# A change to a kernel

A Trainium2 kernel in raw Bass. Each change is traced through the code before it is run; then its result is given, and at the end why.

## The inputs

From the reference program:

~~~python
kernel_name = 'mk_gnn_preln_d2_gnn_r64_7dc5a7'
_drawn_inputs = setup_inputs
def setup_inputs(seed: int=0):
    np.random.seed(seed)
    _w = jnp.asarray
    def _rec_inputs():
        import jax
        import jax.numpy as jnp
        _gk = jax.random.key(seed)
        x = -0.0009044 + 1 * jax.random.normal(jax.random.fold_in(_gk, 1), (100000, 32), jnp.float32)
        src = jax.random.randint(jax.random.fold_in(_gk, 2), (50000,), 0, 100000, jnp.int32)
        dst = jax.random.randint(jax.random.fold_in(_gk, 3), (50000,), 0, 100000, jnp.int32)
        _o = jnp.argsort(dst, stable=True)
        src = src[_o]
        dst = dst[_o]
        edge_attr_32 = 0.000196303 + 1.00016 * jax.random.normal(jax.random.fold_in(_gk, 12), (50000, 32), jnp.float32)
        return (x, src, dst, edge_attr_32)
    x, src, dst, edge_attr_32 = _rec_inputs()
    def _L0_gnn_setup():
        import jax, jax.numpy as jnp
        import numpy as np
        N_NODES = 50000
        N_EDGES = 12500
        X_DIM = 32
        E_DIM = 32
        HID = 64
        OUT = 32
        key = jax.random.key(seed)
        ks = jax.random.split(key, 6)
        x = jax.random.normal(ks[0], (N_NODES, X_DIM), dtype=jnp.float32)
        edge_index = jax.random.randint(ks[1], (2, N_EDGES), 0, N_NODES, dtype=jnp.int64)
        edge_attr = jax.random.normal(ks[2], (N_EDGES, E_DIM), dtype=jnp.float32)
        in_dim = 2 * X_DIM + E_DIM
        W1 = jax.random.normal(ks[3], (in_dim, HID), dtype=jnp.float32) * (1.0 / np.sqrt(in_dim))
        b1 = jnp.zeros((HID,), dtype=jnp.float32)
        W2 = jax.random.normal(ks[4], (HID, OUT), dtype=jnp.float32) * (1.0 / np.sqrt(HID))
        b2 = jnp.zeros((OUT,), dtype=jnp.float32)
        return {'x': x, 'edge_index': edge_index, 'edge_attr': edge_attr, 'W1': W1, 'b1': b1, 'W2': W2, 'b2': b2}
    _L0_gnn_all = _L0_gnn_setup()
    _L0_gnn_in = {k: v for k, v in _L0_gnn_all.items() if k in ('W1', 'b1', 'W2', 'b2')}
    del _L0_gnn_all
    def _L1_gnn_setup():
        import jax, jax.numpy as jnp
        import numpy as np
        N_NODES = 100000
        N_EDGES = 25000
        D_FEAT = 32
        key = jax.random.key(seed)
        k1, k2, k3 = jax.random.split(key, 3)
        h = jax.random.normal(k1, (N_NODES, D_FEAT), dtype=jnp.float32)
        src = jax.random.randint(k2, (N_EDGES,), 0, N_NODES, dtype=jnp.int64)
        dst = jax.random.randint(k3, (N_EDGES,), 0, N_NODES, dtype=jnp.int64)
        return {'h': h, 'src': src, 'dst': dst}
    _L1_gnn_all = _L1_gnn_setup()
    _L1_gnn_in = {k: v for k, v in _L1_gnn_all.items() if k in ()}
    del _L1_gnn_all
    return {'x': x, 'src': src, 'dst': dst, 'edge_attr_32': edge_attr_32, 'L0_gnn_W1': _L0_gnn_in['W1'], 'L0_gnn_b1': _L0_gnn_in['b1'], 'L0_gnn_W2': _L0_gnn_in['W2'], 'L0_gnn_b2': _L0_gnn_in['b2']}
def setup_inputs(seed=0):
    import zlib
    import numpy as np
    out = dict(_drawn_inputs(seed))
    spreads = {'L0_gnn_b1': (0.0, 0.505), 'L0_gnn_b2': (0.0, 0.293)}
    factors = {}
    for name, (base, spread) in spreads.items():
        noise = np.random.default_rng([zlib.crc32(name.encode()), seed]).standard_normal(out[name].shape)
        drawn = base * np.exp(spread * noise) if base else spread * noise
        out[name] = jnp.asarray(drawn.astype(out[name].dtype))
    for name, factor in factors.items():
        out[name] = (out[name] * factor).astype(out[name].dtype)
    return out
~~~

## The kernel

This version passes the check below. Parts that the changes do not touch are left out, as marked.

~~~python
from contextlib import ExitStack
import concourse.bass as bass
from concourse import mybir
F32 = mybir.dt.float32
BF16 = mybir.dt.bfloat16
I32 = mybir.dt.int32
ALU = mybir.AluOpType
ACT = mybir.ActivationFunctionType
AX_X = mybir.AxisListType.X
P = 128
EPS = 1e-05
BIG = 3.0e38
OUTSIDE = 1 << 17
RE = 512
NB = 8
BE = NB * P
TILE = 2 * P
SHIFT = 8
HALF = 4
SLOTS = 2
def first(i):
    return isinstance(i, int) and i == 0
def used(eng, signal, count):
    if not first(count):
        eng.wait_ge(signal, count)
def gnn_kernel(nc, x, src, dst, edge_attr, W1, b1, W2, b2, out):
    N, D = x.shape
    E = src.shape[0]
    IN, HID = W1.shape
    G = 2 * -(-E // BE)
    FULL = E // RE
    TAIL = E - FULL * RE
    C = G * RE // P
    CR = RE // P
    J = C // NB
    NT = -(-N // TILE)
    W = HALF - 1
    LASTP = (N - (NT - 1) * TILE) // 2
    LT = NT - 1 - (J - 1) * NB
    STEPS = 2 * J * NB
    M = STEPS // NB
    SJ = -(-STEPS // P)
    NX = (J - 1) // 4
    FK = (E - (J - 1) * BE) // P
    RK = E - (J - 1) * BE - FK * P
    TURNS = (J + 1) // 2
# ... lines 47 to 49 left out
    masks = nc.dram_tensor("segment_masks", (G, RE), F32, kind="Internal").ap()
    ends_dram = nc.dram_tensor("chunk_ends", (G, CR), F32, kind="Internal").ap()
    steps_dram = nc.dram_tensor("merge_steps", (2, SJ * P), I32, kind="Internal").ap()
    x2 = nc.dram_tensor("x_after_layer_0", (N, D), F32, kind="Internal").ap()
    xsrc = nc.dram_tensor("x_at_src", (J, P, NB, D), F32, kind="Internal").ap()
    with ExitStack() as ctx:
        def sb(name, shape, dt=F32):
            return ctx.enter_context(nc.sbuf_tensor(name, shape, dt))
        def sem(name):
            return ctx.enter_context(nc.semaphore(name))
        def sems(name, n=SLOTS):
            return [sem(f"{name}{u}") for u in range(n)]
        nodes = sb("nodes", [P, (C + W) * 2 * (D + 1)])
# ... lines 63 to 65 left out
        ident = sb("ident", [P, P])
# ... lines 67 to 70 left out
        w2_sb = sb("w2_sb", [HID + 1, D])
# ... lines 72 to 77 left out
        SLOT_T, PREV, TILES, CHUNKS, SLOT_C, WORDS = 0, NB, NB + 4, 2 * NB + 4, 3 * NB + 4, 4 * NB + 4
# ... lines 79 to 81 left out
        def piece(k, dt=F32):
            v = flat[0:G, k * RE:(k + 1) * RE]
            return v if dt == F32 else v.bitcast(dt)
# ... lines 85 to 87 left out
        before = flat[:, o:o + SJ * C].rearrange("p (j c) -> p j c", c=C)
# ... lines 89 to 106 left out
        o += 5 * SJ
        ab_i = flat[:, o:o + 2 * SJ].bitcast(I32).rearrange("p (w j) -> p w j", w=2)
        o += 2 * SJ
        assert o <= C * (D + 1)
        idx_now = sb("idx_now", [P, SLOTS, NB], I32)
        xs = sb("xs", [P, SLOTS, NB, D])
        row_now = sb("row_now", [P, SLOTS, NB, D])
        last_now = sb("last_now", [P, SLOTS, NB], I32)
        pick = sb("pick", [P, 2, HALF, 2, P])
        shared = [sb(f"shared{k}", [P, BE]) for k in range(3)]
        pick_bf = shared[2][:, :].bitcast(BF16).rearrange("p (f q h n) -> p f q h n", f=2, q=HALF, h=2)
        R2 = 2 * NB
        dc = shared[0][:, 0:R2 * D].rearrange("p (r d) -> p r d", d=D)
        dq = shared[0][:, R2 * D:2 * R2 * D].rearrange("p (r d) -> p r d", d=D)
        dy = [shared[1][:, u * R2 * D:(u + 1) * R2 * D].rearrange("p (r d) -> p r d", d=D) for u in range(2)]
        dstat = sb("dstat", [P, 4, R2])
        xb = sb("xb", [P, NB, D])
        cen = sb("cen", [P, 2, NB, D])
        sq = sb("sq", [P, 2, NB, D])
        st = sb("st", [P, 4, 2, NB])
        feats = sb("feats", [P, NB, IN])
        featT = shared[0][0:IN, :]
        hidT = shared[1][0:HID + 1, :]
        pen_sb = shared[2][0:D, :]
        picks_flat = pick[:, :, :, :, :].rearrange("p f q h n -> p (f q h n)")
        maxT = picks_flat[0:D, 0:BE]
        tmp = picks_flat[:, BE:BE + NB * D].rearrange("p (k d) -> p k d", d=D)
        carry = sb("carry", [D, 1])
        cen2, sq2 = cen[:, 0], sq[:, 0]
        st2 = st[:, :, 0, :]
        x2n = [shared[2][:, u * R2 * D:(u + 1) * R2 * D].rearrange("p (r d) -> p r d", d=D) for u in range(2)]
        banks = [ctx.enter_context(nc.psum_tensor(f"banks{k}", [P, BE], F32)) for k in range(3)]
        edge_bank = ctx.enter_context(nc.psum_tensor("edge_bank", [P, RE], F32))
        featT_ps, hidT_ps, msgT_ps = banks[0][0:IN, :], banks[1][0:HID, :], banks[2][0:D, :]
# ... lines 141 to 144 left out
        edge_ps = edge_bank[:, 0:NB * D].rearrange("p (k d) -> p k d", d=D)
# ... lines 146 to 155 left out
        idx_copied, gathered, xs_stored = sems("idx_copied"), sems("gathered"), sems("xs_stored")
        x_in = sem("x_in")
        pick_ready, pickT_ready, pickT_copied, spread = (sems(n) for n in (
            "pick_ready", "pickT_ready", "pickT_copied", "spread"))
        added = sems("added")
        d_summed, d_centred, d_squared, d_var, d_std, d_recip, d_h, d_ready = (sem(n) for n in (
            "d_summed", "d_centred", "d_squared", "d_var", "d_std", "d_recip", "d_h", "d_ready"))
        dense_stored = sem("dense_stored")
        xb_in, attr_in, pen_in = sem("xb_in"), sem("attr_in"), sem("pen_in")
        ones_set = sem("ones_set")
        summed, centred_s, centred_d, squared, var_ready, std_ready, recip_ready, feats_ready = (sem(n) for n in (
            "summed", "centred_s", "centred_d", "squared", "var_ready", "std_ready", "recip_ready", "feats_ready"))
        featT_ready, featT_copied, hidden_ready, hidden_copied, msg_ready = (sem(n) for n in (
            "featT_ready", "featT_copied", "hidden_ready", "hidden_copied", "msg_ready"))
        scanned, carried, segmax_ready, cand_ready = (sem(n) for n in (
            "scanned", "carried", "segmax_ready", "cand_ready"))
# ... lines 172 to 181 left out
        pool_held, pe_held, sp_held = sem("pool_held"), sem("pe_held"), sem("sp_held")
        block = ctx.enter_context(nc.Block())
        def pairs(eng, turn):
            turn(0, SLOTS)
            with eng.Fori(1, TURNS - 1) as i:
                turn(i, SLOTS)
            turn(TURNS - 1, 1)
        def node_rows(t, j):
            return t[j * NB * TILE:(j + 1) * NB * TILE, :].rearrange("(t p h) d -> p t h d", p=P, h=2)
# ... lines 191 to 194 left out
        attr = edge_attr[0:(J - 1) * BE, :].rearrange("(j k p) d -> j p k d", p=P, k=NB)
        def copy_nodes(eng, dram, dram4, tiles, j, done, load):
            def move(s, d):
                (eng.dma_start(s, d) if load else eng.dma_start(d, s)).then_inc(done, 16)
            if isinstance(j, int) and j == J - 1:
                move(tiles[:, 0:LT], dram[n0:n1, :].rearrange("(t p h) d -> p t h d", p=P, h=2))
                move(tiles[0:LASTP, LT], dram[n1:N, :].rearrange("(p h) d -> p h d", h=2))
            else:
                move(tiles, dram4[j])
        def rows(v):
            return v.rearrange("(g e) -> g e", e=RE)
        def one(v):
            return v.rearrange("(g e) -> g e", g=1)
        def step_words(eng, i, at, n, top=C - 1):
            row = steps[0:1, :, :].rearrange("a m w -> a (m w)")
            row = row[:, i * WORDS + at:i * WORDS + at + n] if isinstance(i, int) else row[:, bass.ds(i * WORDS + at, n)]
            _, v = nc.values_load_multi_w_load_instructions(
                row, engines=(eng.engine,), min_val=0, max_val=top,
                skip_runtime_bounds_check_because="the table was clamped to these bounds")
            return v
        @block.sync
        def _(sp):
            sp.wait_ge(padded, 4)
            sp.dma_start(src_rows[0:FULL, :], rows(src[0:FULL * RE])).then_inc(lists_in, 16)
            sp.dma_start(src_rows[FULL:G, 0:TAIL], one(src[FULL * RE:E])).then_inc(lists_in, 16)
            sp.dma_start(dst_rows[0:FULL, :], rows(dst[0:FULL * RE])).then_inc(lists_in, 16)
            sp.dma_start(dst_rows[FULL:G, 0:TAIL], one(dst[FULL * RE:E])).then_inc(lists_in, 16)
            sp.dma_start(next_rows[0:FULL, :], rows(dst[1:FULL * RE + 1])).then_inc(lists_in, 16)
            sp.dma_start(next_rows[FULL:G, 0:TAIL - 1], one(dst[FULL * RE + 1:E])).then_inc(lists_in, 16)
            sp.dma_start(prev_rows[0:1, 1:RE], one(dst[0:RE - 1])).then_inc(lists_in, 16)
            sp.dma_start(prev_rows[1:FULL, :], rows(dst[RE - 1:FULL * RE - 1])).then_inc(lists_in, 16)
            sp.dma_start(prev_rows[FULL:G, 0:TAIL], one(dst[FULL * RE - 1:E - 1])).then_inc(lists_in, 16)
            def load_x(j):
                used(sp, x_in, 16 * j)
                if isinstance(j, int) and j == J - 1:
                    sp.wait_ge(x_pad, 1)
                sp.sem_inc(sp_held, 1)
                copy_nodes(sp, x, node_x, xn[:, J * NB - NB:J * NB] if isinstance(j, int) and j == J - 1
                           else xn[:, bass.ds(j * NB, NB)], j, x_in, True)
            def store_src(i, u):
                sp.wait_ge(gathered[u], 16 * NB * (i + 1))
                sp.sem_inc(sp_held, 1)
                sp.dma_start(xsrc[i * SLOTS + u], xs[:, u]).then_inc(xs_stored[u], 16)
            def early(i):
                for u in range(SLOTS):
                    load_x(4 * i + 2 * u)
                    load_x(4 * i + 2 * u + 1)
                    store_src(i, u)
# ... lines 243 to 245 left out
            load_x(J - 1)
            with sp.Fori(NX, TURNS - 1) as i:
                for u in range(SLOTS):
                    store_src(i, u)
            store_src(TURNS - 1, 0)
            sp.wait_ge(masks_out, 16)
            sp.wait_ge(pickT_ready[0], M)
            sp.wait_ge(pickT_ready[1], M)
            def load_edges(i, n):
                for u in range(n):
                    j = i * SLOTS + u
                    sp.wait_ge(xs_stored[u], 16 * (i + 1))
                    sp.sem_inc(sp_held, 1)
                    used(sp, centred_s, j)
                    sp.sem_inc(sp_held, 1)
                    sp.dma_start(xb[:, :, :], xsrc[j]).then_inc(xb_in, 16)
                    used(sp, scanned, j)
                    sp.sem_inc(sp_held, 1)
                    sp.dma_start(pen_sb.rearrange("d (g e) -> d g e", e=RE),
                                 masks[2 * J - 2:2 * J, :].partition_broadcast(D) if isinstance(j, int) and j == J - 1
                                 else masks[bass.ds(j * 2, 2), :].partition_broadcast(D)).then_inc(pen_in, 16)
                    used(sp, featT_ready, j)
                    sp.sem_inc(sp_held, 1)
                    if isinstance(j, int) and j == J - 1:
                        sp.dma_start(feats[:, 0:FK, 2 * D:IN],
                                     edge_attr[j * BE:j * BE + FK * P, :].rearrange("(k p) d -> p k d", p=P)
                                     ).then_inc(attr_in, 16)
                        sp.dma_start(feats[0:RK, FK, 2 * D:IN], edge_attr[j * BE + FK * P:E, :]).then_inc(attr_in, 16)
                    else:
                        sp.dma_start(feats[:, :, 2 * D:IN], attr[j]).then_inc(attr_in, 16)
            pairs(sp, load_edges)
            sp.wait_ge(gathered2[0], 16 * NB * TURNS)
            sp.wait_ge(scanned, J)
            def load_x2(i, n):
                for u in range(n):
                    used(sp, final_ready[u], i)
                    sp.sem_inc(sp_held, 1)
                    copy_nodes(sp, x2, node_2, x2n[u].rearrange("p (t h) d -> p t h d", h=2), i * SLOTS + u,
                               x2n_in[u], True)
            pairs(sp, load_x2)
        @block.gpsimd
        def _(pool):
# ... lines 288 to 290 left out
            pool.memset(prev_rows, -1).then_inc(padded, 1)
            pool.memset(ident[:, :], 0.0).then_inc(ident_zero, 1)
            pool.wait_ge(ident_zero, 1)
            pool.affine_select(out=ident[:, :], in_=ident[:, :], compare_op=ALU.not_equal, fill=1.0,
# ... lines 295 to 300 left out
            def gathers(table, indices, copied, landed, free):
                pool.tensor_copy(idx_now[:, 0, :], indices[:, 0:NB]).then_inc(copied[0], 1)
                def turn(i, n):
                    for u in range(n):
# ... lines 305 to 307 left out
                        for k in range(NB):
# ... lines 309 to 316 left out
                            pool.indirect_dma_start(
                                xs[:, u, k, :], None, table,
                                bass.IndirectOffsetOnAxis(ap=idx_now[:, u, k:k + 1], axis=0)).then_inc(landed[u], 16)
                pairs(pool, turn)
            pool.wait_ge(ready, 1)
            gathers(x, src_idx, idx_copied, gathered, lambda i, u: used(pool, xs_stored[u], 16 * i))
            pool.wait_ge(dense_stored, 16 * (J + 1))
            def scatter(i, n):
                for u in range(n):
                    pool.wait_ge(x2_staged[u], i + 1)
                    pool.sem_inc(pool_held, 1)
                    for k in range(NB):
                        pool.indirect_dma_start(
                            x2, bass.IndirectOffsetOnAxis(ap=last_now[:, u, k:k + 1], axis=0),
                            row_now[:, u, k, :], None, bounds_check=N - 1, oob_is_err=False
                        ).then_inc(x2_scattered[u], 16)
            pairs(pool, scatter)
            pool.wait_ge(x2_scattered[0], 16 * NB * TURNS)
            pool.wait_ge(x2_scattered[1], 16 * NB * (TURNS - 1))
            def xs_used(i, u):
                if not first(i):
                    pool.wait_ge(centred2, i * SLOTS + u - 1)
            gathers(x2, src_idx, idx2_copied, gathered2, xs_used)
        @block.vector
        def _(dve):
            chain = [0]
            def link(ins):
                chain[0] += 1
                ins.then_inc(prep, 1)
                dve.wait_ge(prep, chain[0])
            dve.memset(zero[:, :], 0.0)
# ... lines 348 to 360 left out
            dve.wait_ge(iotas_ready, 4)
            dve.tensor_tensor(ends, last_tile, chunk_i, ALU.add).then_inc(ends_ready, 1)
            dve.tensor_scalar(penalty, same_prev, 1.0, BIG, ALU.subtract, ALU.mult).then_inc(masks_ready, 1)
            dve.scalar_tensor_tensor(last_f, same_next, float(OUTSIDE), dst_rows,
                                     ALU.mult, ALU.add).then_inc(rows_f_ready, 1)
            dve.wait_ge(ident_ready, 1)
            dve.tensor_copy(ident_bf[:, :], ident[:, :]).then_inc(ident_bf_ready, 1)
            dve.tensor_copy(node_of[:, :], node_i)
            dve.tensor_copy(tile_base[:, :], base_i)
# ... lines 370 to 387 left out
            def halves(at, n):
                return steps[0:1, :, at:at + n].rearrange("a m (f q) -> a m f q", q=HALF)
# ... lines 390 to 399 left out
            def merge(i, picks, pick_done, free, sums, sums_ready, target, prev, totals, between):
                v = step_words(dve, i, PREV, 4 + 2 * NB) if not first(i) else step_words(dve, i, TILES, 2 * NB)
                tiles, chunks = v[-2 * NB:-NB], v[-NB:]
                for f in range(2):
                    used(dve, free[f], i)
                    for q in range(HALF):
                        n = f * HALF + q
                        ins = dve.tensor_scalar(picks[:, f, q].rearrange("p h n -> p (h n)"), node_of[:, :],
                                                tile_base[:, bass.ds(tiles[n], 1)], dst_col[:, bass.ds(chunks[n], 1)],
                                                ALU.add, ALU.is_equal)
                    ins.then_inc(pick_done[f], 1)
                    between(f)
                if not first(i):
# ... lines 413 to 415 left out
                between(3)
            def add(i, where, sums, sums_ready, target, totals, between):
                for f in range(2):
                    dve.wait_ge(sums_ready[f], i)
                    dve.wait_ge(totals[1 - f], i)
                    dve.tensor_tensor(target(where[f]), target(where[f]), sums[f], ALU.add).then_inc(totals[f], 1)
                    if f == 0:
                        between(2)
            def plain(i):
                X = (xn[:, i * NB:(i + 1) * NB] if isinstance(i, int) else xn[:, bass.ds(i * NB, NB)]
                     ).rearrange("p t h d -> p (t h) d")
                S, V, T, R = (dstat[:, n, :] for n in range(4))
                Sb, Rb = (t.unsqueeze(2).to_broadcast([P, R2, D]) for t in (S, R))
                def part(k):
                    if k == 0:
                        dve.wait_ge(x_in, 16 * (i + 1) + (16 if isinstance(i, int) and i == J - 1 else 0))
                        dve.tensor_reduce(S, X, AX_X, ALU.add).then_inc(d_summed, 1)
                    elif k == 1:
                        dve.wait_ge(d_summed, i + 1)
                        dve.scalar_tensor_tensor(dc, Sb, -1.0 / D, X, ALU.mult, ALU.add).then_inc(d_centred, 1)
                    elif k == 2:
                        dve.wait_ge(d_squared, i + 1)
                        dve.tensor_reduce(V, dq, AX_X, ALU.add).then_inc(d_var, 1)
                    else:
                        dve.wait_ge(d_std, i + 1)
                        dve.reciprocal(R, T).then_inc(d_recip, 1)
                        dve.wait_ge(d_recip, i + 1)
                        used(dve, dense_stored, 16 * i)
                        dve.scalar_tensor_tensor(dy[0], dc, 0.0, Rb, ALU.max, ALU.mult).then_inc(d_h, 1)
                        dve.wait_ge(d_h, i + 1)
                        dve.tensor_tensor(dy[0], dy[0], X, ALU.add).then_inc(d_ready, 1)
                return part
            def nothing(k):
                pass
            def at_chunk(a):
                return edges[:, bass.ds(a, HALF), 0:D]
            def spread_turn(i, dense):
                merge(i, pick_bf, pick_ready, pickT_ready, xdst_ps, spread, at_chunk, 2, added,
                      plain(i) if dense else nothing)
# ... lines 455 to 464 left out
            dve.wait_ge(d_ready, J)
            dve.wait_ge(dense_stored, 16 * (J + 1))
            dve.wait_ge(spread[1], M)
            dve.memset(acc[:, C:C + W], 0.0)
            dve.memset(hidT[HID:HID + 1, :], 1.0).then_inc(ones_set, 1)
            dve.memset(carry[:, :], 0.0).then_inc(carried, 1)
            def scan(j):
                dve.wait_ge(msg_ready, j)
                dve.wait_ge(pen_in, 16 * j)
                dve.wait_ge(carried, j)
                if not (isinstance(j, int) and j == 1):
                    dve.wait_ge(segmax_ready, j - 1)
                dve.tensor_tensor_scan(maxT, pen_sb, msgT_ps, carry[:, 0:1], ALU.add, ALU.max
                                       ).then_inc(scanned, 1)
            def node_values(j, i, u):
                b = j - 1
                dve.wait_ge(scanned, j)
                dve.tensor_copy(carry[:, :], maxT[:, BE - 1:BE]).then_inc(carried, 1)
                dve.wait_ge(segmax_ready, j)
                dve.tensor_tensor(tmp, edge_ps, feats[:, :, D:2 * D], ALU.max).then_inc(cand_ready, 1)
                dve.wait_ge(cand_ready, j)
                used(dve, x2_scattered[u], 16 * NB * i)
                if isinstance(b, int):
                    xd, li = edges[:, b * NB:(b + 1) * NB, 0:D], last_idx[:, b * NB:(b + 1) * NB]
                else:
                    xd, li = edges[:, bass.ds(b * NB, NB), 0:D], last_idx[:, bass.ds(b * NB, NB)]
                dve.tensor_tensor(row_now[:, u], tmp, xd, ALU.add)
                dve.tensor_copy(last_now[:, u, :], li).then_inc(x2_staged[u], 1)
            def layer0(i, u):
                j = i * SLOTS + u
                XD = edges[:, j * NB:(j + 1) * NB, 0:D] if isinstance(j, int) else edges[:, bass.ds(j * NB, NB), 0:D]
                S, V, T, R = (st[:, n] for n in range(4))
                Sb, Rb = (t.unsqueeze(3).to_broadcast([P, 2, NB, D]) for t in (S, R))
                dve.wait_ge(xb_in, 16 * (j + 1))
                dve.tensor_reduce(S[:, 0], xb[:, :, :], AX_X, ALU.add)
                dve.tensor_reduce(S[:, 1], XD, AX_X, ALU.add).then_inc(summed, 1)
                dve.wait_ge(summed, j + 1)
                dve.scalar_tensor_tensor(cen[:, 0], Sb[:, 0], -1.0 / D, xb[:, :, :], ALU.mult, ALU.add
                                         ).then_inc(centred_s, 1)
                dve.scalar_tensor_tensor(cen[:, 1], Sb[:, 1], -1.0 / D, XD, ALU.mult, ALU.add).then_inc(centred_d, 1)
                if not first(j):
                    scan(j)
                dve.tensor_copy((acc[:, j * NB:(j + 1) * NB] if isinstance(j, int) else acc[:, bass.ds(j * NB, NB)]
                                 ).rearrange("p t h d -> p (t h d)"),
                                zero[:, 0:1].to_broadcast([P, R2 * (D + 1)])).then_inc(acc_zero, 1)
                dve.wait_ge(squared, j + 1)
                dve.tensor_reduce(V, sq[:, :, :, :], AX_X, ALU.add).then_inc(var_ready, 1)
                if not first(j):
                    node_values(j, i if u else i - 1, 1 - u)
                dve.wait_ge(std_ready, j + 1)
                dve.reciprocal(R, T).then_inc(recip_ready, 1)
                dve.wait_ge(recip_ready, j + 1)
                for s in range(2):
                    ins = dve.scalar_tensor_tensor(feats[:, :, s * D:(s + 1) * D], cen[:, s], 0.0, Rb[:, s],
                                                   ALU.max, ALU.mult)
                ins.then_inc(feats_ready, 1)
            pairs(dve, lambda i, n: [layer0(i, u) for u in range(n)])
            scan(J)
            node_values(J, TURNS - 1, 0)
            dve.wait_ge(acc_zero, J)
            def at_tile(b):
                return acc[:, bass.ds(b, HALF)].rearrange("p t h d -> p (t h d)")
            flat_sums = [s.rearrange("p q h d -> p (q h d)") for s in sum_ps]
            def sum_turn(i, between):
                merge(i, pick, pick2_ready, sum_ready, flat_sums, sum_ready, at_tile, 0, added2, between)
            def layer1(i, u):
                j = i * SLOTS + u
                X = xs[:, u]
                H = edges[:, j * NB:(j + 1) * NB, 0:D] if isinstance(j, int) else edges[:, bass.ds(j * NB, NB), 0:D]
                S, V, T, R = (st2[:, n, :] for n in range(4))
                Sb, Rb = (t.unsqueeze(2).to_broadcast([P, NB, D]) for t in (S, R))
                dve.wait_ge(gathered2[u], 16 * NB * (i + 1))
                dve.tensor_reduce(S, X, AX_X, ALU.add).then_inc(summed2, 1)
                dve.wait_ge(summed2, j + 1)
                dve.scalar_tensor_tensor(cen2, Sb, -1.0 / D, X, ALU.mult, ALU.add).then_inc(centred2, 1)
                dve.wait_ge(squared2, j + 1)
                dve.tensor_reduce(V, sq2, AX_X, ALU.add).then_inc(var2, 1)
                dve.wait_ge(std2, j + 1)
                dve.reciprocal(R, T).then_inc(recip2, 1)
                dve.wait_ge(recip2, j + 1)
                dve.scalar_tensor_tensor(H, cen2, 0.0, Rb, ALU.max, ALU.mult).then_inc(h2_ready, 1)
                sum_turn(j, nothing)
            dve.sem_inc(added2[1], 1)
# ... lines 548 to 553 left out
            def result(i, n):
                for u in range(n):
                    j = i * SLOTS + u
                    A = (acc[:, j * NB:(j + 1) * NB] if isinstance(j, int) else acc[:, bass.ds(j * NB, NB)]
                         ).rearrange("p t h d -> p (t h) d")
                    deg, rdeg = dstat[:, 0, :], dstat[:, 1, :]
                    dve.tensor_scalar(deg.unsqueeze(2), A[:, :, D:D + 1], 1.0, None, ALU.max).then_inc(deg_ready, 1)
                    dve.wait_ge(deg_ready, j + 1)
                    dve.reciprocal(rdeg, deg).then_inc(rdeg_ready, 1)
# ... lines 563 to 566 left out
                    dve.wait_ge(mean_ready, j + 1)
                    dve.wait_ge(x2n_in[u], 16 * (i + 1) + (16 if n == 1 else 0))
                    dve.tensor_tensor(dy[u], dy[u], x2n[u], ALU.add).then_inc(final_ready[u], 1)
            pairs(dve, result)
        @block.scalar
        def _(act):
            act.dma_start(w1_sb[:, :], W1).then_inc(weights_in, 16)
            act.dma_start(w2_sb[0:HID, :], W2).then_inc(weights_in, 16)
            act.dma_start(w2_sb[HID:HID + 1, :], b2.rearrange("(a d) -> a d", a=1)).then_inc(weights_in, 16)
            act.dma_start(b1_sb[:, :], b1.rearrange("(d a) -> d a", a=1)).then_inc(weights_in, 16)
            act.wait_ge(ends_ready, 1)
            act.dma_start(ends_dram, ends).then_inc(ends_out, 16)
            act.wait_ge(ends_out, 16)
            act.dma_start(ends_all, ends_dram.rearrange("g k -> (g k)").partition_broadcast(P)).then_inc(ends_in, 16)
            act.wait_ge(masks_ready, 1)
            act.dma_start(masks, penalty).then_inc(masks_out, 16)
            act.wait_ge(steps_ready, 2)
            with nc.allow_non_contiguous_dma(reason="a table of 1,792 words"):
# ... lines 585 to 592 left out
            def spread_turn(i, dense):
                for f in range(2):
                    act.wait_ge(pickT_ready[f], i + 1)
                    used(act, spread[f], i)
                    act.activation(pick[:, f].rearrange("p q h n -> p (q h n)"), pickT_ps[f], ACT.Copy
                                   ).then_inc(pickT_copied[f], 1)
                    if dense and f == 0:
                        act.wait_ge(d_centred, i + 1)
                        act.activation(dq, dc, ACT.Square, scale=D ** -0.5).then_inc(d_squared, 1)
                if dense:
                    act.wait_ge(d_var, i + 1)
                    act.activation(dstat[:, 2, :], dstat[:, 1, :], ACT.Sqrt, bias=eps_sb[:, 0:1]).then_inc(d_std, 1)
                    act.wait_ge(d_ready, i + 1)
                    copy_nodes(act, x2, node_2, dy[0].rearrange("p (t h) d -> p t h d", h=2), i, dense_stored, False)
# ... lines 607 to 612 left out
            def layer0(i, u):
                j = i * SLOTS + u
                act.wait_ge(centred_s, j + 1)
                act.activation(sq[:, 0], cen[:, 0], ACT.Square, scale=D ** -0.5)
                act.wait_ge(centred_d, j + 1)
                act.activation(sq[:, 1], cen[:, 1], ACT.Square, scale=D ** -0.5).then_inc(squared, 1)
                act.wait_ge(var_ready, j + 1)
                act.activation(st[:, 2], st[:, 1], ACT.Sqrt, bias=eps_sb[:, 0:1]).then_inc(std_ready, 1)
                act.wait_ge(featT_ready, j + 1)
                act.activation(featT, featT_ps, ACT.Copy).then_inc(featT_copied, 1)
                act.wait_ge(hidden_ready, j + 1)
                act.activation(hidT[0:HID, :], hidT_ps, ACT.Relu, bias=b1_sb[:, 0:1]).then_inc(hidden_copied, 1)
            pairs(act, lambda i, n: [layer0(i, u) for u in range(n)])
            def layer1(i, u):
                j = i * SLOTS + u
                act.wait_ge(centred2, j + 1)
                act.activation(sq2, cen2, ACT.Square, scale=D ** -0.5).then_inc(squared2, 1)
                act.wait_ge(var2, j + 1)
                act.activation(st2[:, 2, :], st2[:, 1, :], ACT.Sqrt, bias=eps_sb[:, 0:1]).then_inc(std2, 1)
            pairs(act, lambda i, n: [layer1(i, u) for u in range(n)])
            def store(i, n):
                for u in range(n):
                    act.wait_ge(final_ready[u], i + 1)
                    copy_nodes(act, out, node_o, dy[u].rearrange("p (t h) d -> p t h d", h=2), i * SLOTS + u,
                               out_stored[u], False)
            pairs(act, store)
            act.wait_ge(out_stored[0], 16 * (TURNS + 1))
            act.wait_ge(out_stored[1], 16 * (TURNS - 1))
        @block.tensor
        def _(pe):
# ... lines 643 to 645 left out
            for n, rows_f in enumerate((src_f, dst_f, last_f)):
                if n >= 2:
                    pe.wait_ge(idx_ready, n - 1)
                for k in range(CR):
                    ins = pe.transpose(idxT_ps[n % 2][:, k, :], rows_f[:, k * P:(k + 1) * P], ident[0:G, 0:G])
                ins.then_inc(idxT_ready, 1)
            pe.wait_ge(ident_bf_ready, 1)
            pe.wait_ge(table_ready, 4)
            def spread_turn(i, dense):
                tiles = step_words(pe, i, TILES, NB)
                slots = step_words(pe, i, SLOT_C, NB, HALF - 1)
                for f in range(2):
                    pe.wait_ge(pick_ready[f], i + 1)
                    used(pe, pickT_copied[f], i)
                    pe.sem_inc(pe_held, 1)
                    for q in range(HALF):
                        for h in range(2):
                            n = q * 2 + h
                            ins = pe.transpose(pickT_ps[f][:, n * P:(n + 1) * P], pick_bf[:, f, q, h, :],
                                               ident_bf[:, :])
                    ins.then_inc(pickT_ready[f], 1)
                if dense:
                    pe.wait_ge(d_summed, i + 1)
                for f in range(2):
                    pe.wait_ge(pickT_copied[f], i + 1)
                    if f:
                        pe.wait_ge(added[1], i + 1)
                    else:
                        used(pe, added[0], i)
                    pe.matmul(xdst_ps[f].rearrange("p q d -> p (q d)"), zero_bf[:, 0:P], zero_bf[:, 0:HALF * D],
                              start=True, stop=True)
                    for q in range(HALF):
                        for h in range(2):
                            n = f * HALF + q
                            ins = pe.matmul(xdst_ps[f][:, bass.ds(slots[n], 1), :].rearrange("p q d -> p (q d)"),
                                            pick[:, f, q, h, :],
                                            xn[:, bass.ds(tiles[f * HALF + q], 1), h, :
                                               ].rearrange("p t d -> p (t d)"),
                                            start=False, stop=True, skip_group_check=True)
                    ins.then_inc(spread[f], 1)
            spread_turn(0, True)
            with pe.Fori(1, J) as i:
                spread_turn(i, True)
            with pe.Fori(J, M) as i:
                spread_turn(i, False)
            pe.wait_ge(weights_in, 64)
            pe.wait_ge(ones_set, 1)
            def segmax(j):
                pe.wait_ge(scanned, j)
                if not (isinstance(j, int) and j == 1):
                    pe.wait_ge(cand_ready, j - 1)
                pe.sem_inc(pe_held, 1)
                for k in range(NB):
                    ins = pe.transpose(edge_ps[:, k, :], maxT[:, k * P:(k + 1) * P], ident[0:D, 0:D])
                ins.then_inc(segmax_ready, 1)
            def layer0(i, u):
                j = i * SLOTS + u
                if not first(j):
                    segmax(j)
                pe.wait_ge(feats_ready, j + 1)
                pe.wait_ge(attr_in, 16 * (j + 1) + (16 if isinstance(j, int) and j == J - 1 else 0))
                used(pe, featT_copied, j)
                pe.sem_inc(pe_held, 1)
                for k in range(NB):
                    ins = pe.transpose(featT_ps[:, k * P:(k + 1) * P], feats[:, k, :], ident[:, :])
                ins.then_inc(featT_ready, 1)
                pe.wait_ge(featT_copied, j + 1)
                for b in range(2):
                    ins = pe.matmul(hidT_ps[:, b * RE:(b + 1) * RE], w1_sb[:, :], featT[:, b * RE:(b + 1) * RE],
                                    start=True, stop=True)
                ins.then_inc(hidden_ready, 1)
                pe.wait_ge(hidden_copied, j + 1)
                for b in range(2):
                    ins = pe.matmul(msgT_ps[:, b * RE:(b + 1) * RE], w2_sb[:, :], hidT[:, b * RE:(b + 1) * RE],
                                    start=True, stop=True)
                ins.then_inc(msg_ready, 1)
            pairs(pe, lambda i, n: [layer0(i, u) for u in range(n)])
            segmax(J)
            pe.wait_ge(cand_ready, J)
            def sum_turn(i, fresh):
                slots = step_words(pe, i, SLOT_T, NB, HALF - 1)
                chunks = step_words(pe, i, CHUNKS, NB)
                if fresh:
                    pe.wait_ge(h2_ready, i + 1)
                for f in range(2):
                    pe.wait_ge(pick2_ready[f], i + 1)
                    if f:
                        pe.wait_ge(added2[1], i + 1)
                    else:
                        used(pe, added2[0], i)
                    pe.matmul(sum_ps[f].rearrange("p q h d -> p (q h d)"), zero_bf[:, 0:P], zero_bf[:, :],
                              start=True, stop=True)
                    for q in range(HALF):
                        for h in range(2):
                            n = f * HALF + q
                            ins = pe.matmul(sum_ps[f][:, bass.ds(slots[n], 1), h, :].rearrange("p q d -> p (q d)"),
                                            pick[:, f, q, h, :],
                                            edges[:, bass.ds(chunks[f * HALF + q], 1), :].rearrange("p c d -> p (c d)"),
                                            start=False, stop=True, skip_group_check=True)
                    ins.then_inc(sum_ready[f], 1)
            sum_turn(0, True)
            with pe.Fori(1, J) as i:
# ... lines 748 to 750 left out
_INS = ['x', 'src', 'dst', 'edge_attr_32', 'L0_gnn_W1', 'L0_gnn_b1', 'L0_gnn_W2', 'L0_gnn_b2']
def kernel(**inputs):
# ... lines 753 to 757 left out
    for name in _INS:
        a = np.ascontiguousarray(inputs[name])
        arrays[f"in_{name}"] = a
        args.append(nc.dram_tensor(f"in_{name}", a.shape, mybir.dt.from_np(a.dtype), kind="ExternalInput").ap())
    out = nc.dram_tensor("out", inputs["x"].shape, F32, kind="ExternalOutput").ap()
# ... lines 763 to 766 left out
~~~

## The check

Each version is built for the chip and then run in the instruction-level simulator with its race detector on. The run must end, and the outputs must be finite and agree with the reference within bounds. A version can fail by a data race, a semaphore race, a deadlock, NaN or inf, wrong values, a read of memory that it has not written, or a refusal by the build. The simulator fills memory that was never written with NaN and refuses most reads of bytes that still belong to an earlier tile.

## Change 1, to the kernel above

~~~diff
--- before.py
+++ after.py
@@ -110,7 +110,7 @@
         assert o <= C * (D + 1)
         idx_now = sb("idx_now", [P, SLOTS, NB], I32)
         xs = sb("xs", [P, SLOTS, NB, D])
-        row_now = sb("row_now", [P, SLOTS, NB, D])
+        row_now = xs
         last_now = sb("last_now", [P, SLOTS, NB], I32)
         pick = sb("pick", [P, 2, HALF, 2, P])
         shared = [sb(f"shared{k}", [P, BE]) for k in range(3)]
@@ -120,17 +120,18 @@
         dq = shared[0][:, R2 * D:2 * R2 * D].rearrange("p (r d) -> p r d", d=D)
         dy = [shared[1][:, u * R2 * D:(u + 1) * R2 * D].rearrange("p (r d) -> p r d", d=D) for u in range(2)]
         dstat = sb("dstat", [P, 4, R2])
-        xb = sb("xb", [P, NB, D])
+        xb = sb("xb", [P, SLOTS, NB, D])
         cen = sb("cen", [P, 2, NB, D])
         sq = sb("sq", [P, 2, NB, D])
         st = sb("st", [P, 4, 2, NB])
-        feats = sb("feats", [P, NB, IN])
         featT = shared[0][0:IN, :]
         hidT = shared[1][0:HID + 1, :]
         pen_sb = shared[2][0:D, :]
         picks_flat = pick[:, :, :, :, :].rearrange("p f q h n -> p (f q h n)")
         maxT = picks_flat[0:D, 0:BE]
         tmp = picks_flat[:, BE:BE + NB * D].rearrange("p (k d) -> p k d", d=D)
+        feats = [sb("feats", [P, NB, IN])[:, :, :],
+                 picks_flat[:, BE + NB * D:BE + NB * (D + IN)].rearrange("p (k c) -> p k c", c=IN)]
         carry = sb("carry", [D, 1])
         cen2, sq2 = cen[:, 0], sq[:, 0]
         st2 = st[:, :, 0, :]
@@ -161,7 +162,7 @@
         d_summed, d_centred, d_squared, d_var, d_std, d_recip, d_h, d_ready = (sem(n) for n in (
             "d_summed", "d_centred", "d_squared", "d_var", "d_std", "d_recip", "d_h", "d_ready"))
         dense_stored = sem("dense_stored")
-        xb_in, attr_in, pen_in = sem("xb_in"), sem("attr_in"), sem("pen_in")
+        xb_in, attr_in, pen_in = sems("xb_in"), sems("attr_in"), sem("pen_in")
         ones_set = sem("ones_set")
         summed, centred_s, centred_d, squared, var_ready, std_ready, recip_ready, feats_ready = (sem(n) for n in (
             "summed", "centred_s", "centred_d", "squared", "var_ready", "std_ready", "recip_ready", "feats_ready"))
@@ -249,31 +250,35 @@
                     store_src(i, u)
             store_src(TURNS - 1, 0)
             sp.wait_ge(masks_out, 16)
-            sp.wait_ge(pickT_ready[0], M)
-            sp.wait_ge(pickT_ready[1], M)
-            def load_edges(i, n):
-                for u in range(n):
-                    j = i * SLOTS + u
-                    sp.wait_ge(xs_stored[u], 16 * (i + 1))
-                    sp.sem_inc(sp_held, 1)
-                    used(sp, centred_s, j)
-                    sp.sem_inc(sp_held, 1)
-                    sp.dma_start(xb[:, :, :], xsrc[j]).then_inc(xb_in, 16)
-                    used(sp, scanned, j)
-                    sp.sem_inc(sp_held, 1)
-                    sp.dma_start(pen_sb.rearrange("d (g e) -> d g e", e=RE),
-                                 masks[2 * J - 2:2 * J, :].partition_broadcast(D) if isinstance(j, int) and j == J - 1
-                                 else masks[bass.ds(j * 2, 2), :].partition_broadcast(D)).then_inc(pen_in, 16)
-                    used(sp, featT_ready, j)
-                    sp.sem_inc(sp_held, 1)
-                    if isinstance(j, int) and j == J - 1:
-                        sp.dma_start(feats[:, 0:FK, 2 * D:IN],
-                                     edge_attr[j * BE:j * BE + FK * P, :].rearrange("(k p) d -> p k d", p=P)
-                                     ).then_inc(attr_in, 16)
-                        sp.dma_start(feats[0:RK, FK, 2 * D:IN], edge_attr[j * BE + FK * P:E, :]).then_inc(attr_in, 16)
-                    else:
-                        sp.dma_start(feats[:, :, 2 * D:IN], attr[j]).then_inc(attr_in, 16)
-            pairs(sp, load_edges)
+            sp.wait_ge(spread[0], M)
+            sp.wait_ge(spread[1], M)
+            def load_edges(i, u):
+                j = i * SLOTS + u
+                sp.wait_ge(xs_stored[u], 16 * (i + 1))
+                if not first(i):
+                    sp.wait_ge(centred_s, j - 1)
+                sp.sem_inc(sp_held, 1)
+                sp.dma_start(xb[:, u], xsrc[j]).then_inc(xb_in[u], 16)
+                if not first(i):
+                    sp.wait_ge(featT_ready, j - 1)
+                sp.sem_inc(sp_held, 1)
+                if isinstance(j, int) and j == J - 1:
+                    sp.dma_start(feats[u][:, 0:FK, 2 * D:IN],
+                                 edge_attr[j * BE:j * BE + FK * P, :].rearrange("(k p) d -> p k d", p=P)
+                                 ).then_inc(attr_in[u], 16)
+                    sp.dma_start(feats[u][0:RK, FK, 2 * D:IN], edge_attr[j * BE + FK * P:E, :]).then_inc(attr_in[u], 16)
+                else:
+                    sp.dma_start(feats[u][:, :, 2 * D:IN], attr[j]).then_inc(attr_in[u], 16)
+                if not first(j):
+                    load_penalties(j - 1)
+            def load_penalties(b):
+                used(sp, scanned, b)
+                sp.sem_inc(sp_held, 1)
+                sp.dma_start(pen_sb.rearrange("d (g e) -> d g e", e=RE),
+                             masks[2 * b:2 * b + 2, :].partition_broadcast(D) if isinstance(b, int)
+                             else masks[bass.ds(b * 2, 2), :].partition_broadcast(D)).then_inc(pen_in, 16)
+            pairs(sp, lambda i, n: [load_edges(i, u) for u in range(n)])
+            load_penalties(J - 1)
             sp.wait_ge(gathered2[0], 16 * NB * TURNS)
             sp.wait_ge(scanned, J)
             def load_x2(i, n):
@@ -468,22 +473,20 @@
             dve.memset(acc[:, C:C + W], 0.0)
             dve.memset(hidT[HID:HID + 1, :], 1.0).then_inc(ones_set, 1)
             dve.memset(carry[:, :], 0.0).then_inc(carried, 1)
-            def scan(j):
-                dve.wait_ge(msg_ready, j)
-                dve.wait_ge(pen_in, 16 * j)
-                dve.wait_ge(carried, j)
-                if not (isinstance(j, int) and j == 1):
-                    dve.wait_ge(segmax_ready, j - 1)
+            def scan(b):
+                dve.wait_ge(msg_ready, b + 1)
+                dve.wait_ge(pen_in, 16 * (b + 1))
+                dve.wait_ge(carried, b + 1)
                 dve.tensor_tensor_scan(maxT, pen_sb, msgT_ps, carry[:, 0:1], ALU.add, ALU.max
                                        ).then_inc(scanned, 1)
-            def node_values(j, i, u):
-                b = j - 1
-                dve.wait_ge(scanned, j)
+            def node_values(i, u):
+                b = i * SLOTS + u
+                dve.wait_ge(scanned, b + 1)
                 dve.tensor_copy(carry[:, :], maxT[:, BE - 1:BE]).then_inc(carried, 1)
-                dve.wait_ge(segmax_ready, j)
-                dve.tensor_tensor(tmp, edge_ps, feats[:, :, D:2 * D], ALU.max).then_inc(cand_ready, 1)
-                dve.wait_ge(cand_ready, j)
+                dve.wait_ge(segmax_ready, b + 1)
+                dve.tensor_tensor(tmp, edge_ps, feats[u][:, :, D:2 * D], ALU.max).then_inc(cand_ready, 1)
                 used(dve, x2_scattered[u], 16 * NB * i)
+                dve.wait_ge(cand_ready, b + 1)
                 if isinstance(b, int):
                     xd, li = edges[:, b * NB:(b + 1) * NB, 0:D], last_idx[:, b * NB:(b + 1) * NB]
                 else:
@@ -495,32 +498,41 @@
                 XD = edges[:, j * NB:(j + 1) * NB, 0:D] if isinstance(j, int) else edges[:, bass.ds(j * NB, NB), 0:D]
                 S, V, T, R = (st[:, n] for n in range(4))
                 Sb, Rb = (t.unsqueeze(3).to_broadcast([P, 2, NB, D]) for t in (S, R))
-                dve.wait_ge(xb_in, 16 * (j + 1))
-                dve.tensor_reduce(S[:, 0], xb[:, :, :], AX_X, ALU.add)
+                dve.wait_ge(xb_in[u], 16 * (i + 1))
+                dve.tensor_reduce(S[:, 0], xb[:, u], AX_X, ALU.add)
                 dve.tensor_reduce(S[:, 1], XD, AX_X, ALU.add).then_inc(summed, 1)
                 dve.wait_ge(summed, j + 1)
-                dve.scalar_tensor_tensor(cen[:, 0], Sb[:, 0], -1.0 / D, xb[:, :, :], ALU.mult, ALU.add
+                dve.scalar_tensor_tensor(cen[:, 0], Sb[:, 0], -1.0 / D, xb[:, u], ALU.mult, ALU.add
                                          ).then_inc(centred_s, 1)
                 dve.scalar_tensor_tensor(cen[:, 1], Sb[:, 1], -1.0 / D, XD, ALU.mult, ALU.add).then_inc(centred_d, 1)
-                if not first(j):
-                    scan(j)
+                if not first(i):
+                    node_values(i - 1, u)
+                dve.wait_ge(squared, j + 1)
+                dve.tensor_reduce(V, sq[:, :, :, :], AX_X, ALU.add).then_inc(var_ready, 1)
                 dve.tensor_copy((acc[:, j * NB:(j + 1) * NB] if isinstance(j, int) else acc[:, bass.ds(j * NB, NB)]
                                  ).rearrange("p t h d -> p (t h d)"),
                                 zero[:, 0:1].to_broadcast([P, R2 * (D + 1)])).then_inc(acc_zero, 1)
-                dve.wait_ge(squared, j + 1)
-                dve.tensor_reduce(V, sq[:, :, :, :], AX_X, ALU.add).then_inc(var_ready, 1)
-                if not first(j):
-                    node_values(j, i if u else i - 1, 1 - u)
                 dve.wait_ge(std_ready, j + 1)
                 dve.reciprocal(R, T).then_inc(recip_ready, 1)
                 dve.wait_ge(recip_ready, j + 1)
                 for s in range(2):
-                    ins = dve.scalar_tensor_tensor(feats[:, :, s * D:(s + 1) * D], cen[:, s], 0.0, Rb[:, s],
+                    ins = dve.scalar_tensor_tensor(feats[u][:, :, s * D:(s + 1) * D], cen[:, s], 0.0, Rb[:, s],
                                                    ALU.max, ALU.mult)
                 ins.then_inc(feats_ready, 1)
-            pairs(dve, lambda i, n: [layer0(i, u) for u in range(n)])
-            scan(J)
-            node_values(J, TURNS - 1, 0)
+                if not first(j):
+                    scan(j - 1)
+            dve.wait_ge(xs_stored[0], 16 * TURNS)
+            dve.wait_ge(xs_stored[1], 16 * (TURNS - 1))
+            for i in range(2):
+                for u in range(SLOTS):
+                    layer0(i, u)
+            with dve.Fori(2, TURNS - 1) as i:
+                for u in range(SLOTS):
+                    layer0(i, u)
+            layer0(TURNS - 1, 0)
+            node_values(TURNS - 2, 1)
+            scan(J - 1)
+            node_values(TURNS - 1, 0)
             dve.wait_ge(acc_zero, J)
             def at_tile(b):
                 return acc[:, bass.ds(b, HALF)].rearrange("p t h d -> p (t h d)")
@@ -621,6 +633,7 @@
                 act.wait_ge(featT_ready, j + 1)
                 act.activation(featT, featT_ps, ACT.Copy).then_inc(featT_copied, 1)
                 act.wait_ge(hidden_ready, j + 1)
+                used(act, msg_ready, j)
                 act.activation(hidT[0:HID, :], hidT_ps, ACT.Relu, bias=b1_sb[:, 0:1]).then_inc(hidden_copied, 1)
             pairs(act, lambda i, n: [layer0(i, u) for u in range(n)])
             def layer1(i, u):
@@ -690,10 +703,15 @@
                 spread_turn(i, False)
             pe.wait_ge(weights_in, 64)
             pe.wait_ge(ones_set, 1)
-            def segmax(j):
-                pe.wait_ge(scanned, j)
-                if not (isinstance(j, int) and j == 1):
-                    pe.wait_ge(cand_ready, j - 1)
+            def messages(b):
+                pe.wait_ge(hidden_copied, b + 1)
+                for c in range(2):
+                    ins = pe.matmul(msgT_ps[:, c * RE:(c + 1) * RE], w2_sb[:, :], hidT[:, c * RE:(c + 1) * RE],
+                                    start=True, stop=True)
+                ins.then_inc(msg_ready, 1)
+            def segmax(b):
+                pe.wait_ge(scanned, b + 1)
+                used(pe, cand_ready, b)
                 pe.sem_inc(pe_held, 1)
                 for k in range(NB):
                     ins = pe.transpose(edge_ps[:, k, :], maxT[:, k * P:(k + 1) * P], ident[0:D, 0:D])
@@ -701,26 +719,24 @@
             def layer0(i, u):
                 j = i * SLOTS + u
                 if not first(j):
-                    segmax(j)
+                    messages(j - 1)
                 pe.wait_ge(feats_ready, j + 1)
-                pe.wait_ge(attr_in, 16 * (j + 1) + (16 if isinstance(j, int) and j == J - 1 else 0))
+                pe.wait_ge(attr_in[u], 16 * (i + 1) + (16 if isinstance(j, int) and j == J - 1 else 0))
                 used(pe, featT_copied, j)
                 pe.sem_inc(pe_held, 1)
                 for k in range(NB):
-                    ins = pe.transpose(featT_ps[:, k * P:(k + 1) * P], feats[:, k, :], ident[:, :])
+                    ins = pe.transpose(featT_ps[:, k * P:(k + 1) * P], feats[u][:, k, :], ident[:, :])
                 ins.then_inc(featT_ready, 1)
                 pe.wait_ge(featT_copied, j + 1)
                 for b in range(2):
                     ins = pe.matmul(hidT_ps[:, b * RE:(b + 1) * RE], w1_sb[:, :], featT[:, b * RE:(b + 1) * RE],
                                     start=True, stop=True)
                 ins.then_inc(hidden_ready, 1)
-                pe.wait_ge(hidden_copied, j + 1)
-                for b in range(2):
-                    ins = pe.matmul(msgT_ps[:, b * RE:(b + 1) * RE], w2_sb[:, :], hidT[:, b * RE:(b + 1) * RE],
-                                    start=True, stop=True)
-                ins.then_inc(msg_ready, 1)
+                if not first(j):
+                    segmax(j - 1)
             pairs(pe, lambda i, n: [layer0(i, u) for u in range(n)])
-            segmax(J)
+            messages(J - 1)
+            segmax(J - 1)
             pe.wait_ge(cand_ready, J)
             def sum_turn(i, fresh):
                 slots = step_words(pe, i, SLOT_T, NB, HALF - 1)
~~~

### Trace

1. The hunks, in order.
 - `row_now = xs`: the scatter rows take the gather buffer.
 - `xb` gains SLOTS. `feats` becomes a list: its own tensor and `picks_flat[:, BE + NB * D:BE + NB * (D + IN)]`.
 - `xb_in` and `attr_in` become one semaphore per slot.
 - SP: the waits on `pickT_ready` become waits on `spread`; `load_edges` works per slot; `load_penalties(b)` runs one block late.
 - DVE: `scan(b)` and `node_values(i, u)` are renumbered, moved and lose or reorder waits. `acc_zero` moves. New `xs_stored` waits, peeled turns 0 and 1.
 - ACT: `used(act, msg_ready, j)` before the Relu.
 - PE: `messages(b)` is split off and runs in the next block; `segmax(b)` moves to the block's end.

2. Constants: J = 49, C = 392, TURNS = 25, M = 98, FK = 6, RK = 80. `pick` holds 2·4·2·128 = 2048 words per partition. `maxT` takes 0:1024, `tmp` 1024:1280, and `feats[1]` 1280:1024+8·128 = 2048. It fits exactly, without overlap. SBUF loses 2 KiB of `row_now` and gains 1 KiB of `xb`, so space shrinks.

3. Who still uses `pick` when `feats[1]` is first written? The spread matmuls read `pick[:, f, q, h, :]`. The first `feats[1]` writer is the attr DMA for j = 1. SP now waits `spread[0]` and `spread[1]` at 98, each attached to the last matmul of its half, and those matmuls waited on `pickT_copied`. `spread` also follows the transposes that read `pick_bf`, so the lost `pickT_ready` waits are covered for `pen_sb`. The DVE writer is behind `dve.wait_ge(spread[1], M)`. At the far end, `merge` rewrites `pick` in layer 1; DVE has by then met `segmax_ready` 49. The Trainium skill's TensorE page says matmuls start and end in program order, so all `feats[1]` transposes are over.

4. `row_now = xs`: can a row be staged over values still being stored to `xsrc`? DVE waits `xs_stored[0]` 16·25 and `xs_stored[1]` 16·24 before any layer 0. These are the final counts from `store_src`, and SP issues them before `load_edges`, with no dependence on layer 0. The next gather into `xs` comes after `x2_scattered` 128·25 and 128·24 on Pool, so all scatters have read their rows. Between scatters, `node_values(i, u)` waits `x2_scattered[u]` at 128·i. In `layer0` the argument is `i - 1`; turn 1 is peeled, giving a Python 0 that `first` recognises, and the loop starts at 2, giving counts from 128. Closed both ways.

5. First trips for a cycle. SP issues edges 0, edges 1, penalties 0 (no `scanned` wait). DVE layer0(0) makes `feats_ready` 1; PE transposes, ACT copies, `hidden_ready` 1, `hidden_copied` 1. DVE layer0(1) makes `feats_ready` 2, then `scan(0)` needs `msg_ready` 1, `pen_in` 16, `carried` 1 from the memset. PE block 1 starts with `messages(0)`, giving `msg_ready` 1, and only at its end waits `scanned` 1 in `segmax(0)`. ACT block 1 waits `msg_ready` 1 before Relu, already on its way. SP edges 2 needs `centred_s` 1 and `featT_ready` 1. DVE layer0(2) runs `node_values(0, 0)`, needing `segmax_ready` 1. Everything progresses.

6. A middle block, j = 20 (i = 10, u = 0). SP edges 20 waits `centred_s` 19 and `featT_ready` 19, then penalties 19 wait `scanned` 19, which is `scan(18)` at the end of DVE layer0(19). DVE layer0(20) runs `node_values(9, 0)`, b = 18, needing `scanned` 19 and `segmax_ready` 19; the latter comes at the end of PE block 19, which needs `scanned` 19 and `cand_ready` 18. `cand_ready` 18 was given in layer0(19). `scan(19)` at the end needs `msg_ready` 20, from the start of PE block 20. No edge leads back.

7. `scan` lost its `segmax_ready` wait. Does `scan(19)` overwrite `maxT` under `segmax(18)`? `node_values(9, 0)` has just waited `segmax_ready` 19 on the same engine, and copied `carry`, making `carried` 20, which `scan(19)` waits for. That also orders the new `carry` value. For `scan(0)` nothing precedes. The order holds.

8. PSUM. `messages(19)` overwrites `msgT_ps`, last read by `scan(18)`: PE block 19 ended with `segmax(18)` waiting `scanned` 19. Hidden matmul 20 overwrites `hidT_ps` after `messages(19)` waited `hidden_copied` 20. `edge_ps` is guarded by `cand_ready` b, `featT_ps` by `featT_copied` j. The tensors `banks[0..2]` and `edge_bank` are separate, so no two of them share a bank. In SBUF, Relu 20 writes `hidT` after `msg_ready` 20, so `messages(19)` has read it.

9. `feats` over two blocks. `node_values(9, 0)` reads `feats[0]` columns 32:64 of block 18 before layer0(20) writes them later on DVE. PE's transposes of block 18 precede `segmax(18)`, which DVE awaited. The attr DMA 20 touches only columns 64:96, and `featT_ready` 19 shows block 18's transposes finished.

10. Slot semaphores. `attr_in[0]` for j = 20 is raised only after PE consumed j = 18's count, through `featT_ready` 19; `xb_in[0]` likewise through `centred_s` 19. Each semaphore therefore has one DMA outstanding, save the last pair. `pen_in` is reissued only after the scan that waited for it. The DMA page warns about two transfers in flight sharing a count; on `xb_in`, `attr_in` and `pen_in` only the final two attr DMAs share one, and PE waits for their full sum 16·25 + 16.

11. The last trips. layer0(24, 0), j = 48: `node_values(23, 0)` is b = 46, then `scan(47)`. Afterwards come `node_values(23, 1)`, `scan(48)`, `node_values(24, 0)`. PE block 48 ends with `segmax(47)`, needing `cand_ready` 47 from b = 46. Then `messages(48)` and `segmax(48)`, needing `cand_ready` 48. SP's `load_penalties(48)` waits `scanned` 48 and supplies `pen_in` 784. Counts end at 49 each. Unloaded attr rows of block 48 hold finite values of block 46, written earlier.

12. Remaining moves: `acc_zero` stays on DVE, and `cand_ready` is still awaited before `tmp` is read. Left-out lines of `gathers` and `merge` are unchanged. Weighing it all: no fault stands. The riskiest access is the staged write into `xs`, closed by the `xs_stored` waits before and the `x2_scattered` waits after. The forecast is a pass.

Verdict before the run: it passes the check (chance of passing: 87 in 100).

### Result

The version passed the check.

## Why change 1 passed

A near version failed with a semaphore race:

~~~text
SemaphoreRace: DVE (I-1549) waits for semaphore $148 xb_in >= 16, which can be met by SP (I-226) (incremented it to 16) and also by SP (I-231) (incremented it to 32): on hardware the wait may pass after either.
~~~

From that version to this one:

~~~diff
--- before.py
+++ after.py
@@ -163,5 +163,5 @@
             "d_summed", "d_centred", "d_squared", "d_var", "d_std", "d_recip", "d_h", "d_ready"))
         dense_stored = sem("dense_stored")
-        xb_in, attr_in, pen_in = sem("xb_in"), sem("attr_in"), sem("pen_in")
+        xb_in, attr_in, pen_in = sems("xb_in"), sems("attr_in"), sem("pen_in")
         ones_set = sem("ones_set")
         summed, centred_s, centred_d, squared, var_ready, std_ready, recip_ready, feats_ready = (sem(n) for n in (
@@ -259,5 +259,5 @@
                     sp.wait_ge(centred_s, j - 1)
                 sp.sem_inc(sp_held, 1)
-                sp.dma_start(xb[:, u], xsrc[j]).then_inc(xb_in, 16)
+                sp.dma_start(xb[:, u], xsrc[j]).then_inc(xb_in[u], 16)
                 if not first(i):
                     sp.wait_ge(featT_ready, j - 1)
@@ -266,8 +266,8 @@
                     sp.dma_start(feats[u][:, 0:FK, 2 * D:IN],
                                  edge_attr[j * BE:j * BE + FK * P, :].rearrange("(k p) d -> p k d", p=P)
-                                 ).then_inc(attr_in, 16)
-                    sp.dma_start(feats[u][0:RK, FK, 2 * D:IN], edge_attr[j * BE + FK * P:E, :]).then_inc(attr_in, 16)
+                                 ).then_inc(attr_in[u], 16)
+                    sp.dma_start(feats[u][0:RK, FK, 2 * D:IN], edge_attr[j * BE + FK * P:E, :]).then_inc(attr_in[u], 16)
                 else:
-                    sp.dma_start(feats[u][:, :, 2 * D:IN], attr[j]).then_inc(attr_in, 16)
+                    sp.dma_start(feats[u][:, :, 2 * D:IN], attr[j]).then_inc(attr_in[u], 16)
                 if not first(j):
                     load_penalties(j - 1)
@@ -499,5 +499,5 @@
                 S, V, T, R = (st[:, n] for n in range(4))
                 Sb, Rb = (t.unsqueeze(3).to_broadcast([P, 2, NB, D]) for t in (S, R))
-                dve.wait_ge(xb_in, 16 * (j + 1))
+                dve.wait_ge(xb_in[u], 16 * (i + 1))
                 dve.tensor_reduce(S[:, 0], xb[:, u], AX_X, ALU.add)
                 dve.tensor_reduce(S[:, 1], XD, AX_X, ALU.add).then_inc(summed, 1)
@@ -722,5 +722,5 @@
                     messages(j - 1)
                 pe.wait_ge(feats_ready, j + 1)
-                pe.wait_ge(attr_in, 16 * (j + 1) + (16 if isinstance(j, int) and j == J - 1 else 0))
+                pe.wait_ge(attr_in[u], 16 * (i + 1) + (16 if isinstance(j, int) and j == J - 1 else 0))
                 used(pe, featT_copied, j)
                 pe.sem_inc(pe_held, 1)
~~~

What breaks in the near version is the counting of loads into the double-buffered `xb`. `load_edges` for j = 0 and j = 1 skips `centred_s`, since `if not first(i)` guards that wait, so both loads can be in flight together.

The near version counts both on one semaphore. Its message says DVE's wait for `xb_in >= 16` can be met by I-226 (to 16) or I-231 (to 32). In the printed code only the `xb` load in `load_edges` raises `xb_in`, by 16 per block, so these are the loads for j = 0 and j = 1, slots 0 and 1. The lines that differ for `xb_in` are `sems("xb_in")`, `.then_inc(xb_in[u], 16)` and `dve.wait_ge(xb_in[u], 16 * (i + 1))`; the other lines split `attr_in` by slot in the same way, and the message does not name it.

With a semaphore per slot, `xb_in[0] >= 16` can be met by slot 0's first load alone. That slot's next load, j = 2, waits `centred_s` 1, which DVE reaches after passing that wait; j = 20 waits `centred_s` 19 in the same way.

Before the change one semaphore sufficed, because `used(sp, centred_s, j)` stood before every load of the single `xb`.

The deciding rule comes from the message, and the Trainium skill's DMA page agrees: engines finish independently, so two transfers sharing a semaphore can fill a count before the first has landed. The near version was not run on a chip.

The trace in hindsight. The forecast was right. Step 10 decided it: "Each semaphore therefore has one DMA outstanding" is the property the near version lacks; its 16·25 + 16 = 416 recounts correctly. The result settles the ordering doubts in steps 3, 4 and 7 as far as the simulator checks them.

Step 11 has a false count: "Counts end at 49 each". `carried` ends at 50, one from the memset and 49 from `node_values`, and `pen_in` ends at 784. Nothing hangs on it. Step 12's "Left-out lines of `gathers` and `merge` are unchanged" rests on the diff alone.

To carry over. When one buffer becomes two and the loads may overlap, check that each slot has its own completion semaphore or that the wait takes the full sum of the loads in flight, and that, with a semaphore per slot, for the count, a slot's next load is ordered after the consumer's wait on the previous one or after that previous load's completion.
